# A change to a kernel

A Trainium2 kernel in Tile for eight cores. Each change is traced through the code before it is run; then its result is given, and at the end why.

## The inputs

From the reference program:

~~~python
kernel_name = 'mk_prb_d1_jaxref_r8_7e4c6c'
~~~

The reference program's inputs, by name, type and shape, before any split over the cores:

~~~text
L0_attn_hidden_states: bfloat16 [4, 1024, 128]
L0_attn_Wq: bfloat16 [1024, 128]
L0_attn_Wk: bfloat16 [1024, 128]
L0_attn_Wv: bfloat16 [1024, 128]
L0_attn_Wa: bfloat16 [16, 128]
L0_attn_ba: bfloat16 [16]
L0_attn_Wb: bfloat16 [16, 128]
L0_attn_bb: bfloat16 [16]
L0_attn_conv_q_w: bfloat16 [1024, 1, 4]
L0_attn_conv_q_b: bfloat16 [1024]
L0_attn_conv_k_w: bfloat16 [1024, 1, 4]
L0_attn_conv_k_b: bfloat16 [1024]
L0_attn_conv_v_w: bfloat16 [1024, 1, 4]
L0_attn_conv_v_b: bfloat16 [1024]
L0_attn_Wg: bfloat16 [1024, 128]
L0_attn_bg: bfloat16 [1024]
L0_attn_Wo: bfloat16 [128, 1024]
L0_ffn_gate_w: bfloat16 [128, 8]
L0_ffn_gate_b: bfloat16 [8]
L0_ffn_w1: bfloat16 [8, 128, 512]
L0_ffn_b1: bfloat16 [8, 512]
L0_ffn_w2: bfloat16 [8, 512, 128]
L0_ffn_b2: bfloat16 [8, 128]
~~~

## The kernel

This version passes the check below. Parts that the changes do not touch are left out, as marked.

~~~python
from concourse import mybir
import concourse.bass as bass
from concourse.kernels.custom_comms.mesh import tile_mesh_allgather_device
F32 = mybir.dt.float32
BF = mybir.dt.bfloat16
ALU = mybir.AluOpType
ACTF = mybir.ActivationFunctionType
AX = mybir.AxisListType
GROUP = [list(range(8))]
NEG = -30000.0
def input_shard_spec():
    b = ("core_a", "core_b")
# ... lines 13 to 24 left out
def bc(ap, shape):
    return ap.to_broadcast(shape)
def kernel(tc, ins, outs):
# ... lines 28 to 31 left out
    NT = 8
# ... lines 33 to 35 left out
    with st:
        P = lambda name, bufs=1: st.enter_context(tc.sbuf_pool(name=name, bufs=bufs))
        cst = P("cst")
        per = P("per")
        wk = P("wk", 2)
        w1p = P("w1p", 1)
        dr = st.enter_context(tc.tile_pool(name="dr", bufs=1, space=bass.MemoryType.DRAM))
        ps = st.enter_context(tc.psum_pool(name="ps", bufs=1))
        NB = {"n": 3, "s": 3, "g": 2}
# ... lines 45 to 51 stand in the diff
        cw = {}
        for n in ("k", "v", "q"):
            cw[n] = per.tile([128, 4, 4], BF, name="cw" + n)
            (nc.scalar if n == "k" else nc.gpsimd).dma_start(out=cw[n][:], in_=A[f"conv_{n}_w"].rearrange("(t p) o k -> p t (o k)", p=128))
        for n in ("k", "v", "q", "g"):
            wraw[n] = wrawt[:, "kvqg".index(n)]
            eng = nc.sync if n in "vg" else nc.scalar
            eng.dma_start(out=wraw[n], in_=A["W" + n].rearrange("(t p) d -> p t d", p=128))
        ones = cst.tile([128, 512], BF, name="ones")
        V.memset(ones[:], 1.0)
        ident = cst.tile([128, 128], BF, name="ident")
        G.affine_select(ident[:], ones[:, 0:128], pattern=[[-1, 128]], compare_op=ALU.is_equal, fill=0.0, base=0, channel_multiplier=1)
# ... lines 64 to 71 left out
        G.memset(brow[:], 0.0)
# ... lines 73 to 86 left out
        G.memset(mb2[:], 0.0)
# ... lines 88 to 94 left out
        G.memset(blk[:], 0.0)
        G.memset(blk[0:64, 0:64], 1.0)
        G.memset(blk[64:128, 64:128], 1.0)
        tri = cst.tile([128, 128], BF, name="tri")
# ... lines 99 to 105 left out
        def tab(cls, bi):
            if act["cls"] != cls:
                act["prev"], act["cur"], act["cls"] = act["cur"], [], cls
            for p in act["prev"]:
                tc.add_manual_dep(bi.ins, p.ins.name, mybir.DependencyInfo(mybir.DependencyClass.NoSync, mybir.DependencyReason.DATA), reason="act table phase")
            act["cur"].append(bi)
            return bi
        gates = {}
        def gate(key, bi):
            if key in gates:
                tc.add_manual_dep(bi.ins, gates[key].ins.name, mybir.DependencyInfo(mybir.DependencyClass.NoSync, mybir.DependencyReason.DATA), reason="order on one engine")
            return bi
        def rsqrt(dst, src, shape, nm):
            y = wk.tile(shape, F32, name="rs_y" + nm, bufs=1)
            t = wk.tile(shape, F32, name="rs_t" + nm, bufs=1)
            V.tensor_scalar(y[:].bitcast(mybir.dt.int32), src.bitcast(mybir.dt.int32), -0.5, 1597463007.0, ALU.mult, ALU.add)
            for it in range(2):
                V.tensor_tensor(t[:], y[:], y[:], ALU.mult)
                V.tensor_tensor(t[:], t[:], src, ALU.mult)
                V.tensor_scalar(t[:], t[:], -0.5, 1.5, ALU.mult, ALU.add)
                V.tensor_tensor(dst if it == 1 else y[:], y[:], t[:], ALU.mult)
# ... lines 127 to 130 left out
        mv = per.tile([128, NT, 2], F32, name="mv")
# ... lines 132 to 138 left out
        xn = per.tile([128, NT, 128], BF, name="xn", tag="xn")
        xnT = per.tile([128, 3 + 1024], BF, name="xnT")
        V.memset(xnT[:, 0:3], 0.0)
        xT = per.tile([128, 1024], BF, name="xT", tag="xn")
        for hf in range(2):
# ... lines 144 to 166 left out
        la = per.tile([128, NT, 8], BF, name="la")
        V.tensor_scalar(la[:], sp[:, :, 0:8], -1.0, None, ALU.mult)
        WTt = per.tile([128, 3, 4, 4, 128], BF, name="WTt", tag="wtt")
        WT = {}
        def wprep(n):
            WT[n] = WTt[:, "kvq".index(n)]
            for ct in range(4):
                dg = wk.tile([128, 4, 128], BF, name="dg", tag="KG", bufs=4)
                V.tensor_tensor(dg[:], bc(ident[:, None, :], [128, 4, 128]), bc(cw[n][:, ct, :, None], [128, 4, 128]), ALU.mult)
                pw = psum([128, 4, 128], F32, "n")
                T.matmul(pw[:], lhsT=wraw[n][:, ct, :], rhs=dg[:], start=True, stop=True)
                if n == "v" and ct % 2:
                    V.tensor_copy(WT[n][:, :, ct, :], pw[:])
                else:
                    S.copy(WT[n][:, :, ct, :], pw[:])
        wprep("k")
        wprep("v")
        bcol = per.tile([128, 2, 4], F32, name="bcol")
        G.tensor_copy(bcol[:], bcol_b[:])
        mb1 = per.tile([128, 4, 4], F32, name="mb1")
        G.tensor_copy(mb1[:], mb1b[:])
        pg = psum([128, 2, 64], F32, "g")
        T.matmul(pg[:, 0, :], lhsT=tri[:], rhs=la[:].rearrange("p n h -> p (n h)"), start=True, stop=True)
        T.matmul(pg[:, 1, :], lhsT=strl[:], rhs=la[:].rearrange("p n h -> p (n h)"), start=True, stop=True)
        gam = per.tile([128, 2, NT, 8], F32, name="gam")
        tab("e1", S.activation(gam[:].rearrange("p a n h -> p a (n h)"), pg[:], ACTF.Exp))
        sqb = per.tile([128, NT, 8], F32, name="sqb")
        tab("e1", S.activation(sqb[:], sp[:, :, 8:16], ACTF.Exp, scale=-0.5))
        Kr = per.tile([128, NT, 512], BF, name="Kr")
        Vr = per.tile([128, NT, 512], BF, name="Vr")
        KQT = per.tile([128, 2, 4, 1024], BF, name="KQT")
        GT = per.tile([128, 4, 1024], BF, name="GT", tag="gt")
        yg = GT
        Krv = Kr[:].rearrange("p n (h d) -> p n h d", h=8)
        Vrv = Vr[:].rearrange("p n (h d) -> p n h d", h=8)
        ss = per.tile([128, NT, 8], F32, name="ss")
        rho = per.tile([128, NT, 8], F32, name="rho")
# ... lines 204 to 210 left out
        X2f = [per.tile([128, 8, 128], BF, name=f"X2f{i}") for i in range(2)]
        WKTp = [per.tile([128, 2, 4, 128], BF, name=f"WKTp{i}") for i in range(3)]
        TT2f = [per.tile([128, 8, 128], BF, name=f"TT2f{i}") for i in range(3)]
# ... lines 214 to 220 stand in the diff
            return f"t{bof[n]}" if n == b[0] else f"x{b[0]}"
        def first(key, bi, done):
# ... lines 223 to 265 stand in the diff
        def sumsq(which, n, sq):
            pq = psum([128, 8, 64], F32, "gs"[1 - which])
# ... lines 268 to 278 stand in the diff
            for i in range(2):
                pe = psum([128, 512], F32, "g")
                T.matmul(pe[:], lhsT=strl[:], rhs=le[:, i * 4:i * 4 + 4, :], start=True, stop=False)
                T.matmul(pe[:], lhsT=ident[:], rhs=negm[:], start=False, stop=True)
                tab(cls, S.activation(E[:, i * 4:i * 4 + 4, :].rearrange("p a b -> p (a b)"), pe[:], ACTF.Exp))
            yield
        def prepG(n, cls):
            lx = wk.tile([128, 8, 64], BF, name="lx", bufs=1)
            gates[f"lx{n}"] = G.tensor_copy(lx[:], bc(la[:, n, :, None], [128, 8, 64]))
            pb = psum([128, 4, 128], F32, "g")
            for hp in range(4):
                T.matmul(pb[:, hp, :], lhsT=lx[:, 2 * hp:2 * hp + 2, :].rearrange("p r d -> p (r d)"), rhs=tri[:], start=True, stop=True)
            GBs[n] = wk.tile([128, 4, 128], BF, name="GB", tag="GB", bufs=4)
            tab(cls, S.activation(GBs[n][:], pb[:], ACTF.Exp))
            yield
        def prepA(n, tg):
            t0 = n * 128
            g0 = (n % 4) * 8
            E = Es[n]
            b = bof[n]
            pt = psum([128, 4, 128], BF, tg)
            for hp in range(4):
                T.transpose(pt[:, hp, :], Kr[:, n, hp * 128:hp * 128 + 128], ident[:])
            S.copy(KQT[:, 0, :, t0:t0 + 128], pt[:])
            yield
            for par in range(2):
# ... lines 305 to 321 stand in the diff
            g0 = (n % 4) * 8
            E, PT = Es[n], PTs[n // 4]
            for par in range(2):
                rows = slice(par * 64, par * 64 + 64)
                pm = psum([128, 4, 128], F32, tg)
                for hp in range(4):
                    T.matmul(pm[:, hp, :], lhsT=KQT[rows, 0, hp, t0:t0 + 128], rhs=KQT[rows, 1, hp, t0:t0 + 128], start=True, stop=True)
                S.copy(PT[:, g0 + par:g0 + 8:2, :], pm[:])
# ... lines 330 to 336 stand in the diff
            yield
            KG = wk.tile([128, 8, 64], BF, name="KG", tag="KG", bufs=4)
            Kt = wk.tile([128, 8, 64], BF, name="Kt", bufs=4)
            tl[n] = (KG, Kt)
# ... lines 341 to 346 stand in the diff
            cpt = cpts[b]
            Ad = wk.tile([128, 33, 32], BF, name="Ad", tag="AT", bufs=1)
            V.transpose(Ad[:, 0:32, :], cpt[:].rearrange("p g t -> p t g"))
            yield
            Td = wk.tile([128, 33, 32], BF, name="Td", bufs=1)
            Tf = Td[:].rearrange("p a b -> p (a b)")
            G.memset(Td[:], 0.0)
            G.memset(Tf[:, 0:1024:33], 1.0)
            def diag16(t):
                return t[:].rearrange("p a b -> p (a b)").rearrange("p (b x) -> p b x", b=2)[:, :, 0:512].rearrange("p b (t s) -> p b t s", s=32)
            Tv, Av = diag16(Td), diag16(Ad)
            for r in range(15):
                m, w = 15 - r, r + 1
                tmp = wk.tile([128, 2, 15, 16], BF, name="tmp", bufs=2)
                V.tensor_tensor(tmp[:, :, 0:m, 0:w], bc(Av[:, :, r + 1:16, r:r + 1], [128, 2, m, w]), bc(Tv[:, :, r:r + 1, 0:w], [128, 2, m, w]), ALU.mult)
                V.tensor_tensor(Tv[:, :, r + 1:16, 0:w], Tv[:, :, r + 1:16, 0:w], tmp[:, :, 0:m, 0:w], ALU.subtract)
                if r % 2:
                    yield
            Tc = wk.tile([128, 32, 32], BF, name="Tc", tag="cT", bufs=1)
            TTc = wk.tile([128, 32, 32], BF, name="TTc", tag="AT", bufs=1)
# ... lines 367 to 373 stand in the diff
                gates[f"t{b}"] = V.tensor_copy(TTe[r, gs, c0:c0 + 32], TTc[r, gs, :])
            for r, c0, c1 in qs:
                (S.copy if c1 else G.tensor_copy)(TTec[r, gs, c1:c1 + 32], TTc[r, gs, :])
            yield
        def newton(n):
            g0 = (n % 4) * 8
            Xc = wk.tile([128, 8, 64], BF, name="Xc", bufs=2)
            T1 = wk.tile([128, 8, 64], BF, name="T1c", bufs=2)
            TT1 = wk.tile([128, 8, 64], BF, name="TT1c", bufs=2)
            X, X2, TT2 = Xf[n % 2], X2f[n % 2], TT2f[n % 3]
# ... lines 384 to 388 left out
            i2 = bc(ident2[:, None, :], [128, 8, 64])
            a, tec, ttec, tte = AIT[:, g0:g0 + 8], Tec[:, g0:g0 + 8], TTec[:, g0:g0 + 8], TTe[:, g0:g0 + 8]
            lo, hi = slice(0, 64), slice(64, 128)
            pp = mm(a, tec)
            V.tensor_tensor(Xc[:], i2, pp[:], ALU.subtract)
            yield
            for q in (lo, hi):
                G.tensor_copy(X[q, :, q], Xc[q])
            pp = mm(tte, Xc)
            S.copy(T1[:], pp[:])
            yield
            pp = mm(a, T1)
            for q in (lo, hi):
                gates[f"x{n}"] = V.tensor_tensor(X2[q, :, q], bc(ident2[q, None, :], [64, 8, 64]), pp[q], ALU.subtract)
            pp = mm(X, ttec)
            S.copy(TT1[:], pp[:])
            yield
            pp = mm(X2, TT1)
            for q in (lo, hi):
                S.copy(TT2[q, :, q], pp[q])
            yield
            pw = psum([128, 4, 128], F32, "n")
            KG = tl[n][0]
            for par in range(2):
                for hp in range(4):
                    T.matmul(pw[par * 64:par * 64 + 64, hp, :], lhsT=KG[:, 2 * hp + par, :], rhs=TT2[:, 2 * hp + par, :], start=(hp == 0), stop=True, skip_group_check=True)
            WKT = WKTp[n % 3]
            for cp in range(2):
                q = slice(cp * 64, cp * 64 + 64)
                S.activation(WKT[:, cp, :, q], pw[:, :, q], ACTF.Copy, scale=-1.0)
            W2[n] = (WKT, TT2)
            yield
        def pair(ap):
            return ap.rearrange("p (h r) d -> p h (r d)", r=2)
        def scan(n):
            WKT, TT2 = W2[n]
            Kt, GB, PT = tl[n][1], GBs[n], PTs[n // 4]
            g0 = (n % 4) * 8
            t0 = n * 128
            U = wk.tile([128, 8, 64], BF, name="U", bufs=2)
            pu = psum([128, 8, 64], F32, "s")
            for h in range(8):
                T.matmul(pu[:, h, :], lhsT=TT2[:, h, :], rhs=Vrv[:, n, h, :], start=(h == 0), stop=False, skip_group_check=True)
            po = None
            first = True
            for cp in range(2):
                c = 2 * n + cp
                H0, H1 = Hbs[c % NH], Hbs[(c + 1) % NH]
# ... lines 437 to 443 stand in the diff
                yield
                if c < 15:
                    ph = psum([128, 4, 128], F32, "s")
                    for hp in range(4):
                        T.matmul(ph[:, hp, :], lhsT=dgm[:, hp, :], rhs=H0[:, hp, :], start=(hp == 0), stop=False, skip_group_check=True)
                    for hp in range(4):
                        T.matmul(ph[:, hp, :], lhsT=pair(Kt[rows])[:, hp], rhs=pair(U[rows])[:, hp], start=False, stop=True, skip_group_check=True)
                    V.tensor_tensor(H1[:], ph[:], bc(blk[:, None, :], [128, 4, 128]), ALU.mult)
                if po is None:
                    po = psum([128, 4, 128], F32, "s")
                for hp in range(4):
                    T.matmul(po[:, hp, cp * 64:cp * 64 + 64], lhsT=H0[:, hp, :], rhs=KQT[:, 0, hp, t0 + cp * 64:t0 + cp * 64 + 64], start=first, stop=False, skip_group_check=True)
                    first = False
                yield
            usq = wk.tile([128, 8, 64], BF, name="usq", bufs=1)
            S.activation(usq[:], pu[:], ACTF.Square)
            for hp in range(4):
                for par in range(2):
                    T.matmul(po[par * 64:par * 64 + 64, hp, :], lhsT=U[:, 2 * hp + par, :], rhs=PT[:, g0 + 2 * hp + par, :], start=False, stop=True, skip_group_check=True)
            V.tensor_tensor(yg[:, :, t0:t0 + 128], po[:], GT[:, :, t0:t0 + 128], ALU.mult)
            sumsq(0, n, usq)
            yield
        def sequential():
            for ct in range(4):
                for hf in range(2):
                    pq = psum([128, 512], F32, "g")
                    T.matmul(pq[:], lhsT=WgT[:, ct, :], rhs=xnT[:, 3 + hf * 512:3 + hf * 512 + 512], start=True, stop=True)
                    S.activation(GT[:, ct, hf * 512:hf * 512 + 512], pq[:], ACTF.Silu, bias=bcol[:, 1, ct:ct + 1])
# ... lines 472 to 474 left out
            aa = wk.tile([128, NT, 8], F32, name="aa", tag="sxy", bufs=1)
            S.activation(aa[:], sp[:, :, 0:8], ACTF.Exp, scale=-1.0)
            nc.sync.dma_start(out=ad[:, :].rearrange("(n p) h -> p n h", p=128), in_=aa[:])
            VT = KQT[:, 0]
            for n in range(NT):
                pt = psum([128, 4, 128], BF, "g")
                for hp in range(4):
                    T.transpose(pt[:, hp, :], KQT[:, 1, hp, n * 128:n * 128 + 128], ident[:])
                qs = wk.tile([128, 512], BF, name="qs", tag="ksq")
                V.tensor_copy(qs[:], pt[:].rearrange("p a b -> p (a b)"))
                nc.sync.dma_start(out=qd[n * 128:n * 128 + 128, :], in_=qs[:])
                nc.sync.dma_start(out=kd[n * 128:n * 128 + 128, :], in_=Kr[:, n, :])
                pt = psum([128, 4, 128], BF, "g")
                for hp in range(4):
                    T.transpose(pt[:, hp, :], Vr[:, n, hp * 128:hp * 128 + 128], ident[:])
# ... lines 490 to 493 left out
            with tc.For_i(0, 1024, 1) as t:
                kq = wk.tile([128, 2, 4, 64], BF, name="kq", tag="ksq")
                ab = wk.tile([128, 4], F32, name="ab", tag="ab", bufs=1)
                uu = wk.tile([128, 3, 4], F32, name="uu", tag="uu", bufs=1)
                for par in range(2):
                    r = slice(par * 64, par * 64 + 64)
                    for j, d in enumerate((kd, qd)):
                        nc.sync.dma_start(out=kq[r, j], in_=bc(d[bass.ds(t, 1), :].rearrange("o (h r d) -> o r h d", r=2, d=64)[:, par], [64, 4, 64]))
                    nc.sync.dma_start(out=ab[r, :], in_=bc(ad[bass.ds(t, 1), :].rearrange("o (h r) -> o r h", r=2)[:, par], [64, 4]))
                V.tensor_tensor(w, st_, kq[:, 0], ALU.mult)
                V.tensor_reduce(uu[:, 0], w, AX.X, ALU.add)
                V.tensor_tensor(uu[:, 0], uu[:, 0], ab[:], ALU.mult)
                V.tensor_tensor(uu[:, 1], VT[:, :, bass.ds(t, 1)].rearrange("p h o -> p (h o)"), uu[:, 0], ALU.subtract)
                V.tensor_tensor(st_, st_, bc(ab[:, :, None], [128, 4, 64]), ALU.mult)
                V.tensor_tensor(w, kq[:, 0], bc(uu[:, 1, :, None], [128, 4, 64]), ALU.mult)
                V.tensor_tensor(st_, st_, w, ALU.add)
                V.tensor_scalar(st_, st_, -5.0, 5.0, ALU.max, ALU.min)
                V.tensor_tensor(w, st_, kq[:, 1], ALU.mult)
                V.tensor_reduce(uu[:, 2], w, AX.X, ALU.add)
                V.tensor_tensor(yg[:, :, bass.ds(t, 1)], uu[:, 2, :, None], GT[:, :, bass.ds(t, 1)], ALU.mult)
        def drive(*gs):
            gs = [g if isinstance(g, tuple) else (g, 1) for g in gs]
            while gs:
                keep_ = []
                for g, k in gs:
                    alive = True
                    for _ in range(k):
                        if next(g, g) is g:
                            alive = False
                            break
                    if alive:
                        keep_.append((g, k))
                gs = keep_
        def pri(off, g):
            g = g() if callable(g) else g
            while True:
                with tc.high_priority(off):
                    if next(g, g) is g:
                        return
                yield
        def chain(*gs):
            for g in gs:
                yield from (g() if callable(g) else g)
        def both(n):
            gs = [newton(n), prepL(n)]
            while gs:
                gs = [g for g in gs if next(g, g) is not g]
                yield
# ... lines 542 to 549 stand in the diff
        utri = cst.tile([128, 128], BF, name="utri")
        G.affine_select(utri[:], ones[:, 0:128], pattern=[[1, 128]], compare_op=ALU.is_ge, fill=0.0, base=0, channel_multiplier=-1)
        srow = cst.tile([128, 2, 128], F32, name="srow")
        for i in range(2):
            G.affine_select(srow[:, i, :], ones[:, 0:128], pattern=[[0, 128]], compare_op=ALU.is_equal, fill=0.0, base=-(i * 64 + 63), channel_multiplier=1)
        ctab = cst.tile([128, 8, 10], F32, name="ctab")
        G.memset(ctab[:], 0.0)
        for b in range(1, 4):
            for r in range(0, 2 * b, 2):
                G.memset(ctab[:, 2 * b:2 * b + 2, r:r + 1], 1.0)
        for p in range(8):
# ... lines 561 to 568 stand in the diff
        for ct in range(4):
            T.transpose(pt[:, ct, :], wraw["g"][:, ct, :], ident[:])
            T.transpose(pt[:, 4 + ct, :], wo[:, ct, :], ident[:])
        V.tensor_copy(WgT[:], pt[:, 0:4, :])
# ... lines 573 to 575 left out
        for hf in range(2):
            pt = psum([128, 4, 128], BF, "s")
            for n4 in range(4):
                T.transpose(pt[:, n4, :], x[:, hf * 4 + n4, :], ident[:])
            gates["xT"] = V.tensor_copy(xT[:, hf * 512:hf * 512 + 512], pt[:].rearrange("p a b -> p (a b)"))
# ... lines 581 to 588 stand in the diff
                pf = psum([128, 512], F32, tg)
                T.matmul(pf[:], lhsT=mw1[:, e, f * 128:(f + 1) * 128], rhs=xnT[:, 3 + hf * 512:3 + hf * 512 + 512], start=True, stop=True)
                S.activation(hT[:, f, :], pf[:], ACTF.Relu, bias=mb1[:, e, f:f + 1])
                if f == 1:
                    yield
            yield
            po = psum([128, 4, 128], F32, tg)
            for t4 in range(4):
                for f in range(4):
                    T.matmul(po[:, t4, :], lhsT=hT[:, f, t4 * 128:(t4 + 1) * 128], rhs=mw2[:, e, f, :], start=(f == 0 and t4 == 0), stop=(f == 3), skip_group_check=True)
            for t4 in range(4):
                n = hf * 4 + t4
                V.scalar_tensor_tensor(acc[:, n, :], po[:, t4, :], wl[:, n, e:e + 1], acc[:, n, :], ALU.mult, ALU.add)
            yield
        def outproj(dst, n0, nn):
            po = psum([128, 4, 128], F32, "g")
            first = True
            for t4 in range(nn):
                n = n0 + t4
                T.matmul(po[:, t4, :], lhsT=wlT[:, n, :], rhs=mb2[:], start=first, stop=False, skip_group_check=True)
                first = False
                for hp in range(4):
                    T.matmul(po[:, t4, :], lhsT=yg[:, hp, n * 128:(n + 1) * 128], rhs=WoT[:, hp, :], start=False, stop=(hp == 3), skip_group_check=True)
            V.tensor_tensor(dst, po[:, 0:nn, :], acc[:, n0:n0 + nn, :], ALU.add)
        def exchange(part, every):
            tile_mesh_allgather_device(tc, every[:], part[:].rearrange("p n d -> p (n d)"), "R p f -> S p R f", replica_groups=GROUP)
        def finish(every, n0, nn):
            ev = every[:].rearrange("p (b h) (n d) -> p b h n d", h=2, d=128)
            for b in range(0, 4, 2):
                V.tensor_tensor(res[:, b:b + 2, n0:n0 + nn], ev[:, b:b + 2, 0], ev[:, b:b + 2, 1], ALU.add)
                for b_ in (b, b + 1):
                    (nc.sync, nc.scalar)[b_ % 2].dma_start(out=out[b_, n0 * 128:(n0 + nn) * 128].rearrange("(n p) d -> p n d", p=128), in_=res[:, b_, n0:n0 + nn])
        def routing():
            plg = psum([128, NT, 8], F32, "s")
            for n in range(NT):
                T.matmul(plg[:, n, :], lhsT=xT[:, n * 128:(n + 1) * 128], rhs=gw[:], start=(n == 0), stop=True, skip_group_check=True)
            pcs = psum([128, 2, 8], F32, "s")
# ... lines 626 to 635 stand in the diff
            mx = per.tile([128, NT, 8], F32, name="mx")
            for n in range(NT):
                V.max(mx[:, n, :], lg[:, n, :])
            sel = per.tile([128, NT, 8], BF, name="sel")
            V.tensor_tensor(sel[:], lg[:], bc(mx[:, :, 1:2], [128, NT, 8]), ALU.is_ge)
            pr = psum([128, NT + 1, 8], F32, "s")
            T.matmul(pr[:, 0:NT, :], lhsT=utri[:], rhs=sel[:], start=True, stop=False, skip_group_check=True)
            for m in range(NT):
                T.matmul(pr[:, m + 1:NT + 1, :], lhsT=ones[:, 0:128], rhs=bc(sel[:, m:m + 1, :], [128, NT - m, 8]), start=False, stop=(m == NT - 1), skip_group_check=True)
# ... lines 645 to 648 left out
            call = per.tile([128, 8, 8], F32, name="call")
            tile_mesh_allgather_device(tc, call[:], cnt[:], "R p f -> S p R f", replica_groups=GROUP)
            pre = wk.tile([128, 8, 8], F32, name="pre")
            V.tensor_tensor(pre[:], call[:], bc(csel[:, 0:8, None], [128, 8, 8]), ALU.mult)
            pfx = wk.tile([128, 8], F32, name="pfx")
            V.tensor_reduce(pfx[:], pre[:].rearrange("p r e -> p e r"), AX.X, ALU.add)
            V.tensor_tensor(rk[:, 0:NT, :], rk[:, 0:NT, :], bc(pfx[:, None, :], [128, NT, 8]), ALU.add)
            keep = wk.tile([128, NT, 8], F32, name="keep")
            V.tensor_scalar(keep[:], rk[:, 0:NT, :], 640.0, None, ALU.is_le)
# ... lines 658 to 667 stand in the diff
            V.tensor_tensor(ex[:], ex[:], bc(den[:, :, None], [128, NT, 8]), ALU.mult)
            wl2 = wk.tile([128, NT, 4], F32, name="wl2")
            V.tensor_scalar(wl[:], ex[:, :, 0:4], csel[:, 8:9], None, ALU.mult)
            V.tensor_scalar(wl2[:], ex[:, :, 4:8], csel[:, 9:10], None, ALU.mult)
            V.tensor_tensor(wl[:], wl[:], wl2[:], ALU.add)
            wlb = per.tile([128, NT, 4], BF, name="wlb")
            V.tensor_copy(wlb[:], wl[:])
            pt = psum([4, NT, 128], BF, "s")
            for n in range(NT):
# ... lines 677 to 699 stand in the diff
        evx = per.tile([128, 4096], BF, name="evx", tag="tte")
        ev1 = evx[:, 0:3072].rearrange("p (r f) -> p r f", r=8)
        ev2 = evx[:, 3072:4096].rearrange("p (r f) -> p r f", r=8)
        def send(part, ev, n0, nn):
            outproj(part[:], n0, nn)
            exchange(part, ev)
        def recv(ev, n0, nn):
            finish(ev, n0, nn)
# ... lines 708 to 714 stand in the diff
        recv(ev1, 4, 3)
        recv(ev2, 7, 1)
        pse = psum([128, 2, 128], F32, "g")
        pga = psum([128, 2, 64], F32, "g")
# ... lines 719 to 721 left out
        gend = wk.tile([128, 2, 8, 17], F32, name="gend", bufs=1)
        xend = wk.tile([128, 2, 8, 17], F32, name="xend", bufs=1)
        car = wk.tile([128, 2, 8, 17], F32, name="car", bufs=1)
# ... lines 725 to 730 left out
        V.tensor_tensor_scan(car[:].rearrange("p a h c -> p (a h c)"), gend[:].rearrange("p a h c -> p (a h c)"), xend[:].rearrange("p a h c -> p (a h c)"), 0.0, ALU.mult, ALU.add)
        sxy = wk.tile([128, 2, NT, 8], F32, name="sxy", bufs=1)
        for i in range(2):
            r = slice(i * 64, i * 64 + 64)
            for a in range(2):
                V.tensor_tensor(sxy[r, a], car[r, a, :, i:16:2].rearrange("p h n -> p n h"), gam[r, 0], ALU.mult)
        V.tensor_tensor(sxy[:], sxy[:], xy[:], ALU.add)
        okt = wk.tile([128, NT * 8], F32, name="okt", bufs=1)
        V.tensor_tensor(okt[:], sxy[:, 0].rearrange("p n h -> p (n h)"), sxy[:, 1].rearrange("p n h -> p (n h)"), ALU.mult)
        V.tensor_scalar(okt[:], okt[:], 4.95 * 4.95, None, ALU.is_le)
        okm = per.tile([128, 8], BF, name="okm", bufs=1)
        V.tensor_reduce(okm[:], okt[:].rearrange("p (n h) -> p h n", h=8), AX.X, ALU.min)
        okall = per.tile([128, 8, 8], BF, name="okall")
        tile_mesh_allgather_device(tc, okall[:], okm[:], "R p f -> S p R f", replica_groups=GROUP)
        okc = wk.tile([1, 1], F32, name="okc", bufs=1)
        pok = psum([1, 64], F32, "g")
        T.matmul(pok[:], lhsT=ones[:, 0:1], rhs=okall[:].rearrange("p a b -> p (a b)"), start=True, stop=True)
        V.tensor_reduce(okc[:], pok[:], AX.X, ALU.add)
        oki = wk.tile([1, 1], mybir.dt.int32, name="oki", bufs=1)
        V.tensor_copy(oki[:], okc[:])
        nok = nc.values_load(oki[0:1, 0:1], min_val=0, max_val=8192)
        with tc.If(nok < 8192):
            sequential()
            for a_ in ((part0, ev0, 0, 4), (part1, ev1, 4, 3), (part2, ev2, 7, 1)):
                send(*a_)
                recv(*a_[1:])
~~~

## The check

Each version is built for the chip and then run in the instruction-level simulator with its race detector on. The run must end, and the outputs must be finite and agree with the reference within bounds. A version can fail by a data race, a semaphore race, a deadlock, NaN or inf, wrong values, a read of memory that it has not written, or a refusal by the build. The simulator fills memory that was never written with NaN and refuses most reads of bytes that still belong to an earlier tile. Tile gives a tile its slot at its first write; tiles of one tag take their slots in the order in which the code first writes them, while other ready work may be reordered; a deadlock over slots is found when the kernel is built.

## Change 1, to the kernel above

~~~diff
--- before.py
+++ after.py
@@ -45,7 +45,7 @@
         def psum(shape, dt=F32, tag="g"):
             return ps.tile(shape, dt, name="ps_" + tag, tag=tag, bufs=NB[tag])
         V, S, G, T = nc.vector, nc.scalar, nc.gpsimd, nc.tensor
-        x = per.tile([128, NT, 128], BF, name="x")
+        x = per.tile([128, NT, 128], BF, name="x", tag="x")
         nc.sync.dma_start(out=x[:], in_=A["hidden_states"][0].rearrange("(n p) d -> p n d", p=128))
         wrawt = per.tile([128, 4, 4, 128], BF, name="wrawt", tag="wraw")
         wraw = {}
@@ -214,7 +214,7 @@
         AIT = per.tile([128, 32, 128], BF, name="AIT")
         PTs = [per.tile([128, 32, 128], BF, name="PT0", tag="pt0"), None]
         Es, GBs, tl, W2, cpts = {}, {}, {}, {}, {}
-        BATCH = ((0, 1), (2, 3, 4, 5), (6, 7))
+        BATCH = ((0, 1), (2, 3), (4, 5, 6, 7))
         bof = {n: i for i, b in enumerate(BATCH) for n in b}
         def lkey(n):
             b = BATCH[bof[n]]
@@ -223,43 +223,47 @@
             if not done:
                 gate(key, bi)
             return True
-        def proj_kv(n, tg="n"):
+        def proj_kv(n, tg="n", cls="s1"):
             d = n < 2
             for j, w in enumerate(("k", "v")):
                 pk = psum([128, 512], F32, tg)
                 for k in range(4):
-                    d = first("pk", T.matmul(pk[:], lhsT=xnT[:, n * 128 + k:n * 128 + k + 128], rhs=WT[w][:, k, :, :], start=(k == 0), stop=False), d)
+                    d = first("pk1", T.matmul(pk[:], lhsT=xnT[:, n * 128 + k:n * 128 + k + 128], rhs=WT[w][:, k, :, :], start=(k == 0), stop=False), d)
                 T.matmul(pk[:], lhsT=ones[:, 0:128], rhs=brow[:, j, :], start=False, stop=True)
-                tab("s0", S.activation((Kr, Vr)[j][:, n, :], pk[:], ACTF.Silu))
+                tab(cls, S.activation((Kr, Vr)[j][:, n, :], pk[:], ACTF.Silu))
                 yield
         def proj_q(hf, tg="n"):
             d = False
             for ct in range(4):
                 pq = psum([128, 512], F32, tg)
                 for k in range(4):
-                    d = first("pk", T.matmul(pq[:], lhsT=WT["q"][:, k, ct, :], rhs=xnT[:, hf * 512 + k:hf * 512 + k + 512], start=(k == 0), stop=(k == 3)), d)
-                tab("s0", S.activation(KQT[:, 1, ct, hf * 512:hf * 512 + 512], pq[:], ACTF.Silu, bias=bcol[:, 0, ct:ct + 1]))
+                    d = first("pk1", T.matmul(pq[:], lhsT=WT["q"][:, k, ct, :], rhs=xnT[:, hf * 512 + k:hf * 512 + k + 512], start=(k == 0), stop=(k == 3)), d)
+                tab("s1", S.activation(KQT[:, 1, ct, hf * 512:hf * 512 + 512], pq[:], ACTF.Silu, bias=bcol[:, 0, ct:ct + 1]))
                 yield
         def proj_g(tg="n"):
             d = False
             for ct in range(4):
                 for hf in range(2):
                     pq = psum([128, 512], F32, tg)
-                    d = first("pk", T.matmul(pq[:], lhsT=WgT[:, ct, :], rhs=xnT[:, 3 + hf * 512:3 + hf * 512 + 512], start=True, stop=True), d)
-                    tab("s0", S.activation(GT[:, ct, hf * 512:hf * 512 + 512], pq[:], ACTF.Silu, bias=bcol[:, 1, ct:ct + 1]))
+                    d = first("pk1", T.matmul(pq[:], lhsT=WgT[:, ct, :], rhs=xnT[:, 3 + hf * 512:3 + hf * 512 + 512], start=True, stop=True), d)
+                    tab("s1", S.activation(GT[:, ct, hf * 512:hf * 512 + 512], pq[:], ACTF.Silu, bias=bcol[:, 1, ct:ct + 1]))
                     yield
         def ssq(n):
-            key = ("none", "none", "t0", "t0", "t0", "t0", "x1", "x1")[n]
-            ksq = wk.tile([128, 512], BF, name="ksq")
-            if n < 4:
-                S.activation(ksq[:], Kr[:, n], ACTF.Square)
-            else:
-                G.tensor_tensor(ksq[:], Kr[:, n], Kr[:, n], ALU.mult)
-            gate(key, V.tensor_reduce(ss[:, n], ksq[:].rearrange("p (h d) -> p h d", h=8), AX.X, ALU.add))
-            V.tensor_scalar(ss[:, n], ss[:, n], 1e-24, None, ALU.max)
-            rsqrt(rho[:, n], ss[:, n], [128, 8], "k")
-            V.tensor_tensor(rho[:, n], rho[:, n], sqb[:, n], ALU.mult)
-            scale(V, Krv[:, n], Krv[:, n], rho[:, n])
+            eng = G if 2 <= n < 6 else V
+            two = slice(n, n + 2)
+            for m in (n, n + 1):
+                ksq = wk.tile([128, 512], BF, name="ksq")
+                if n < 4:
+                    S.activation(ksq[:], Kr[:, m], ACTF.Square)
+                else:
+                    G.tensor_tensor(ksq[:], Kr[:, m], Kr[:, m], ALU.mult)
+                (V.tensor_reduce(ss[:, m], ksq[:].rearrange("p (h d) -> p h d", h=8), AX.X, ALU.add))
+                yield
+            V.tensor_scalar(ss[:, two], ss[:, two], 1e-24, None, ALU.max)
+            rsqrt(rho[:, two], ss[:, two], [128, 2, 8], "k")
+            V.tensor_tensor(rho[:, two], rho[:, two], sqb[:, two], ALU.mult)
+            for m in (n, n + 1):
+                scale(eng, Krv[:, m], Krv[:, m], rho[:, m])
             yield
         def scale(eng, dst, src, sc):
             return eng.tensor_tensor(dst, src, bc(sc[:, :, None], [128, 8, 64]), ALU.mult)
@@ -268,11 +272,16 @@
             for h in range(8):
                 T.matmul(pq[:, h, :], lhsT=Es[n][:, h, :], rhs=sq[:, h, :], start=(h == 0), stop=True, skip_group_check=True)
             V.tensor_reduce(xy[:, which, n, :], pq[:], AX.X, ALU.max)
+        les = {}
+        def prepEl(n):
+            les[n] = le = wk.tile([128, 8, 128], BF, name="le", bufs=2)
+            gates[f"le{n}"] = (V if n in (1, 3, 5) else G).tensor_tensor(le[:], bc(tri[:, None, :], [128, 8, 128]), bc(la[:, n, :, None], [128, 8, 128]), ALU.mult)
         def prepE(n, cls):
-            le = wk.tile([128, 8, 128], BF, name="le", bufs=2)
-            gates[f"le{n}"] = (V if n in (1, 3) else G).tensor_tensor(le[:], bc(tri[:, None, :], [128, 8, 128]), bc(la[:, n, :, None], [128, 8, 128]), ALU.mult)
+            if n not in les:
+                prepEl(n)
+            le = les[n]
             if n in (4, 5):
-                E = wtb[:, 32 + (n - 4) * 8:40 + (n - 4) * 8, :]
+                E = per.tile([128, 8, 128], BF, name=f"E{n}", tag=("x", "xn")[n - 4])
             else:
                 E = wk.tile([128, 8, 128], BF, name="E", bufs=4)
             Es[n] = E
@@ -305,17 +314,17 @@
                 rows = slice(par * 64, par * 64 + 64)
                 pm = psum([128, 4, 128], F32, tg)
                 for hp in range(4):
-                    gates["pk" if n < 2 else "pk1"] = T.matmul(pm[:, hp, :], lhsT=KQT[rows, 0, hp, t0:t0 + 128], rhs=KQT[rows, 0, hp, t0:t0 + 128], start=True, stop=True)
+                    gates[f"pk{n}"] = T.matmul(pm[:, hp, :], lhsT=KQT[rows, 0, hp, t0:t0 + 128], rhs=KQT[rows, 0, hp, t0:t0 + 128], start=True, stop=True)
                 V.tensor_tensor(AIT[:, g0 + par:g0 + 8:2, :], pm[:], E[:, par:8:2, :], ALU.mult)
                 yield
             if n == BATCH[b][0]:
                 cpts[b] = wk.tile([128, 32, 32], BF, name="cpt", tag="cT", bufs=1)
-                if b != 1:
-                    G.memset(cpts[b][:, 16 - 8 * b:32 - 8 * b, :], 0.0)
+                if b < 2:
+                    G.memset(cpts[b][:, 16 - 16 * b:32 - 16 * b, :], 0.0)
             for q in range(4):
                 r = slice(q * 32, q * 32 + 32)
-                V.tensor_copy(cpts[b][r, g0:g0 + 8, :], AIT[r, g0:g0 + 8, q * 32:q * 32 + 32])
-            G.affine_select(AIT[:, g0:g0 + 8, :], AIT[:, g0:g0 + 8, :], pattern=[[0, 8], [-1, 128]], compare_op=ALU.not_equal, fill=1.0, base=0, channel_multiplier=1)
+                gates[f"cp{n}"] = V.tensor_copy(cpts[b][r, g0:g0 + 8, :], AIT[r, g0:g0 + 8, q * 32:q * 32 + 32])
+            gates[f"as{n}"] = G.affine_select(AIT[:, g0:g0 + 8, :], AIT[:, g0:g0 + 8, :], pattern=[[0, 8], [-1, 128]], compare_op=ALU.not_equal, fill=1.0, base=0, channel_multiplier=1)
             yield
         def prepP(n, tg):
             t0 = n * 128
@@ -330,7 +339,6 @@
                 G.tensor_tensor(PT[:, g0 + par:g0 + 8:2, :], PT[:, g0 + par:g0 + 8:2, :], E[:, par:8:2, :], ALU.mult)
                 yield
         def prepL(n):
-            t0 = n * 128
             ksq = wk.tile([128, 8, 64], BF, name="ksq")
             gate(lkey(n), V.tensor_tensor(ksq[:], Krv[:, n], Krv[:, n], ALU.mult))
             sumsq(1, n, ksq)
@@ -341,6 +349,9 @@
             scale(G, KG[:], Krv[:, n], gam[:, 0, n])
             gate(lkey(n), scale(V, Vrv[:, n], Vrv[:, n], sqb[:, n]))
             scale(G, Kt[:], Krv[:, n], gam[:, 1, n])
+            yield
+        def prepM(n):
+            t0 = n * 128
             gate(lkey(n), V.tensor_tensor(KQT[:, 0, :, t0:t0 + 128], KQT[:, 1, :, t0:t0 + 128], GBs[n][:], ALU.mult))
             yield
         def t16(b):
@@ -367,7 +378,7 @@
             V.transpose(Tc[:].rearrange("p g s -> p s g"), Td[:, 0:32, :].rearrange("p t s -> p s t"))
             V.transpose(TTc[:].rearrange("p g t -> p t g"), Td[:, 0:32, :])
             qs = [(slice(q * 32, q * 32 + 32), q * 32, (q % 2) * 32) for q in range(4)]
-            gs = (slice(0, 16), slice(0, 32), slice(16, 32))[b]
+            gs = (slice(0, 16), slice(16, 32), slice(0, 32))[b]
             for r, c0, c1 in qs:
                 V.tensor_copy(Tec[r, gs, c1:c1 + 32], Tc[r, gs, :])
             for r, c0, c1 in qs:
@@ -437,7 +448,7 @@
                 rows = slice(cp * 64, cp * 64 + 64)
                 if c < 15:
                     dgm = wk.tile([128, 4, 128], BF, name="dgm", bufs=3)
-                    gate("lx3", G.tensor_tensor(dgm[:], bc(ident[:, None, :], [128, 4, 128]), bc(GB[:, :, cp * 64 + 63:cp * 64 + 64], [128, 4, 128]), ALU.mult))
+                    gate("as1", G.tensor_tensor(dgm[:], bc(ident[:, None, :], [128, 4, 128]), bc(GB[:, :, cp * 64 + 63:cp * 64 + 64], [128, 4, 128]), ALU.mult))
                 for hp in range(4):
                     T.matmul(pair(pu)[:, hp, :], lhsT=WKT[:, cp, hp, :], rhs=H0[:, hp, :], start=False, stop=True, skip_group_check=True)
                 S.copy(U[rows, :, :], pu[rows, :, :])
@@ -542,8 +553,9 @@
         def call(f, *a):
             f(*a)
             yield
-        drive(chain(*[g(n, "e1") for n in range(4) for g in (prepE, prepG)]))
-        wprep("q")
+        drive(chain(prepE(0, "e1"), prepE(1, "e1")))
+        for n in (2, 3):
+            prepEl(n)
         ident2 = cst.tile([128, 64], F32, name="ident2")
         for q in (0, 64):
             G.tensor_scalar(ident2[q:q + 64, :], ident[q:q + 64, q:q + 64], 2.0, None, ALU.mult)
@@ -561,8 +573,7 @@
             G.memset(ctab[:, p:p + 1, 8 + p % 2:9 + p % 2], 1.0)
         G.memset(Hbs[0][:], 0.0)
         for tz in [TTe, Tec, TTec] + Xf + X2f + TT2f + WKTp:
-            gate("lx3", G.memset(tz[:].bitcast(F32), 0.0))
-        kv = [proj_kv(n) for n in range(4)]
+            gate("le2", G.memset(tz[:].bitcast(F32), 0.0))
         WgT = per.tile([128, 4, 128], BF, name="WgT")
         WoT = per.tile([128, 4, 128], BF, name="WoT")
         pt = psum([128, 8, 128], BF, "s")
@@ -581,8 +592,6 @@
         wl = per.tile([128, NT, 4], F32, name="wl")
         wlT = per.tile([128, NT, 128], BF, name="wlT")
         gate("le1", V.memset(wlT[:], 0.0))
-        acc = per.tile([128, NT, 128], F32, name="acc", tag="wraw")
-        gate("le3", V.tensor_scalar(acc[:], x[:], 0.5, None, ALU.mult))
         def moe(hf, e, tg="n"):
             hT = wk.tile([128, 4, 512], BF, name="hT", bufs=1)
             for f in range(4):
@@ -626,10 +635,10 @@
             T.matmul(pcs[:, 0, :], lhsT=ones[:, 0:128], rhs=gw[:], start=True, stop=True, skip_group_check=True)
             T.matmul(pcs[:, 1, :], lhsT=ones[0:1, 0:128], rhs=gb[:], start=False, stop=True, skip_group_check=True)
             csb = wk.tile([128, 2, 8], F32, name="csb")
-            gate("le3", V.tensor_copy(csb[:], pcs[:]))
+            gate("le1", V.tensor_copy(csb[:], pcs[:]))
             lg = per.tile([128, NT, 8], F32, name="lg")
             t8 = wk.tile([128, NT, 8], F32, name="t8")
-            gate("le3", V.tensor_tensor(t8[:], bc(mv[:, :, 0:1], [128, NT, 8]), bc(csb[:, 0:1, :], [128, NT, 8]), ALU.mult))
+            gate("le1", V.tensor_tensor(t8[:], bc(mv[:, :, 0:1], [128, NT, 8]), bc(csb[:, 0:1, :], [128, NT, 8]), ALU.mult))
             V.tensor_tensor(lg[:], plg[:], t8[:], ALU.subtract)
             V.tensor_tensor(lg[:], lg[:], bc(rstd[:, :, None], [128, NT, 8]), ALU.mult)
             V.tensor_tensor(lg[:], lg[:], bc(csb[:, 1:2, :], [128, NT, 8]), ALU.add)
@@ -658,10 +667,10 @@
             V.tensor_tensor(keep[:], keep[:], sel[:], ALU.mult)
             ex = wk.tile([128, NT, 8], F32, name="ex")
             V.tensor_tensor(ex[:], lg[:], bc(mx[:, :, 0:1], [128, NT, 8]), ALU.subtract)
-            tab("e1", S.activation(ex[:], ex[:], ACTF.Exp))
+            tab("e1b", S.activation(ex[:], ex[:], ACTF.Exp))
             den = wk.tile([128, NT], F32, name="den")
             V.tensor_tensor(den[:], mx[:, :, 1], mx[:, :, 0], ALU.subtract)
-            tab("e1", S.activation(den[:], den[:], ACTF.Exp))
+            tab("e1b", S.activation(den[:], den[:], ACTF.Exp))
             V.tensor_scalar(den[:], den[:], 1.0, None, ALU.add)
             V.reciprocal(den[:], den[:])
             V.tensor_tensor(ex[:], ex[:], keep[:], ALU.mult)
@@ -677,23 +686,29 @@
                 T.transpose(pt[:, n, :], wlb[:, n, :], ident[:])
             V.tensor_copy(wlT[0:4], pt[:])
             yield
+        drive(chain(proj_kv(0, cls="s0"), proj_kv(1, cls="s0")))
+        drive(pri(300, chain(ssq(0), prepA(0, "g"), prepA(1, "g"))))
+        drive(pri(1000, t16(0)))
         drive(routing())
-        drive(chain(kv[0], ssq(0), kv[1], ssq(1), prepA(0, "g"), prepA(1, "g")))
-        drive(pri(1000, t16(0)))
-        drive(pri(-600, chain(kv[2], ssq(2), kv[3], ssq(3), proj_q(0), proj_kv(4, "s"), ssq(4), proj_kv(5, "s"), ssq(5), prepP(0, "g"), prepP(1, "g"), proj_q(1, "s"), proj_kv(6, "s"), proj_kv(7, "s"), proj_g("s"))))
-        wtb = per.tile([128, 48, 128], BF, name="wtb", tag="wtt")
+        drive(chain(prepE(2, "e1b"), prepE(3, "e1b"), *[prepG(n, "e1b") for n in range(4)]))
+        wprep("q")
+        drive(chain(proj_kv(2), proj_kv(3), ssq(2), proj_q(0)))
+        acc = per.tile([128, NT, 128], F32, name="acc", tag="wraw")
+        gate("cp1", V.tensor_scalar(acc[:], x[:], 0.5, None, ALU.mult))
+        drive(chain(pri(1000, both(0)), both(1)), (chain(prepA(2, "g"), prepA(3, "g")), 2))
+        drive(pri(1000, t16(1)))
+        drive(chain(prepP(0, "s"), prepP(1, "s"), prepM(0), prepM(1)))
+        drive(chain(lambda: scan(0), lambda: scan(1)), chain(prepP(2, "g"), prepP(3, "g")))
+        drive(pri(-300, chain(proj_kv(4, "n"), proj_kv(5, "n"), ssq(4), proj_kv(6, "n"), proj_kv(7, "n"), ssq(6), proj_q(1, "n"), proj_g("n"))))
+        wtb = per.tile([128, 32, 128], BF, name="wtb", tag="wtt")
         PTs[1] = wtb[:, 0:32, :]
-        drive(pri(1000, both(0)))
-        drive(chain(both(1)), (chain(prepA(2, "g"), prepA(3, "g"), prepE(4, "e2"), prepE(5, "e2"), prepA(4, "g"), prepA(5, "g")), 2))
-        drive(pri(1000, t16(1)))
-        drive(chain(lambda: scan(0), lambda: scan(1)), chain(*[prepP(n, "g") for n in range(2, 6)]))
-        drive(pri(-1500, chain(ssq(6), ssq(7), prepE(6, "e2"), prepG(4, "e2"), prepE(7, "e2"), prepG(5, "e2"), moe(0, 0, "n"), moe(0, 1, "n"))))
-        drive(pri(1000, both(2)))
+        drive(pri(1000, chain(both(2), prepM(2))))
         part0 = per.tile([128, 4, 128], BF, name="part0")
-        drive(chain(*[(lambda n=n: scan(n)) for n in range(2, 6)]),
-              (chain(both(3), prepA(6, "g"), prepA(7, "g"), both(4), pri(1000, t16(2)), prepG(6, "e2"), both(5), prepG(7, "e2"), prepP(6, "g"), prepP(7, "g")), 4))
-        drive(pri(-1000, chain(moe(0, 2), moe(0, 3), call(lambda: outproj(part0[:], 0, 4)), *[moe(1, e) for e in range(4)])))
-        drive(pri(1000, both(6)))
+        drive(chain(*[(lambda n=n: scan(n)) for n in range(2, 4)]),
+              (chain(both(3), prepM(3), *[g for n in range(4, 8) for g in (prepE(n, "e2"), prepA(n, "g"))], pri(1000, t16(2))), 3))
+        drive(chain(*[prepG(n, "e2") for n in range(4, 8)], *[prepP(n, "g") for n in range(4, 8)]))
+        drive(pri(-1000, chain(moe(0, 0), moe(0, 1), moe(0, 2), moe(0, 3), call(lambda: outproj(part0[:], 0, 4)), *[moe(1, e) for e in range(4)])))
+        drive(pri(1000, chain(both(4), prepM(4))))
         part1 = per.tile([128, 3, 128], BF, name="part1")
         part2 = per.tile([128, 1, 128], BF, name="part2")
         ev0 = per.tile([128, 8, 512], BF, name="ev0", tag="pt0")
@@ -708,7 +723,9 @@
         def early():
             exchange(part0, ev0)
             yield
-        drive(chain(lambda: scan(6)), chain(both(7)), chain(early()))
+        drive(chain(*[(lambda n=n: scan(n)) for n in range(4, 7)]),
+              (chain(*[g for n in range(5, 8) for g in (both(n), prepM(n))]), 2),
+              chain(early()))
         res = per.tile([128, 4, NT, 128], BF, name="res", tag="mw")
         drive((lambda: scan(7))(), call(send, part1, ev1, 4, 3), call(recv, ev0, 0, 4))
         send(part2, ev2, 7, 1)
~~~

### Trace

1. Hunks in order.
 - `x` gets tag "x".
 - `BATCH` becomes (0,1),(2,3),(4,5,6,7).
 - `proj_kv` takes a `cls`. The gates of the projections become "pk1", and the q and g activations move to class "s1".
 - `ssq(n)` now handles n and n+1, with `rsqrt` tiles of [128,2,8].
 - `prepEl` is split out of `prepE` (tag `le`, 2 slots). E4 and E5 move to tags "x" and "xn".
 - `prepA` gets the gate names `pk{n}`, `cp{n}` and `as{n}`, and a new `cpt` memset range.
 - `prepM` is split from `prepL`.
 - `t16` gets new `gs` slices.
 - `dgm` is gated on "as1", the tz memsets on "le2", and the csb and t8 operations on "le1".
 - `acc` moves later, and routing's exponentials become "e1b".
 - `wtb` shrinks to 32 groups.
 - The whole driver order is rewritten, and the calls of `proj_g`, `proj_q`, `moe` and `scan` move.

2. Batches. For b=0, `g0` is 0 and 8, and the memset covers 16:32. For b=1, `g0` is 16 and 24, and the memset covers 0:16. For b=2, `g0` is 0, 8, 16 and 24, so all 32 groups are copied and no memset is needed. The slices `(slice(0, 16), slice(16, 32), slice(0, 32))[b]` match these ranges. Every group of `cpt` has a writer before `V.transpose(Ad[:, 0:32, :], ...)`.

3. Gates. `gates["pk1"]` is a TensorE matmul from `prepA(1)`, and its users are TensorE matmuls. "as1" is a GpSimd instruction and gates the GpSimd `dgm`. "le2" is on GpSimd, since n=2 is not in (1, 3, 5), and gates GpSimd memsets. "le1" and "cp1" are on VectorE and gate VectorE operations. Each key is set earlier in the code than its use, so these edges close no cycle.

4. `le`, 2 slots. le0 and le1 are read inside `prepE(0)` and `prepE(1)`. Only then does `for n in (2, 3): prepEl(n)` write le2 and le3, which `prepE(2)` and `prepE(3)` read before le4 exists. There is no slot cycle.

5. Does E4 in tag "x" overwrite an `x` still needed? The last printed read of `x` is `acc = 0.5 * x`, coded before `prepE(4)`. E5 follows xT, whose last printed read is in `routing`, also earlier. Both are 8·128·2 = 2048 bytes, the size of the tiles they replace. `acc` itself takes "wraw" after `wprep("q")` and after the transposes of `wraw["g"]`. These hold on the printed lines.

6. E, 4 slots: tiles 0, 1, 2, 3, 6, 7. E6 needs E0 free. Its last reader is `sumsq(0, 0, usq)` in `scan(0)`, coded before `prepE(6)`; E7 and `scan(1)` are alike. GB4 likewise needs `scan(0)`, which is coded earlier.

7. `ssq` operands. `ss[:, two]`, `sqb[:, two]` and `rho[:, two]` are all [128,2,8], like the `rsqrt` tiles. `scale(G, ...)` touches SBUF only, so the GpSimd restriction on PSUM is not met. `ssq(0)`, `ssq(2)`, `ssq(4)` and `ssq(6)` each run after the projections of both their tiles.

8. AIT reuse. `prepA(4)` writes groups 0:8, read by `newton(0)` earlier. `prepA(7)` writes 24:32, read by `newton(3)`, and `both(3)` heads that same chain. `t16(2)` overwrites `Tec`, `TTec` and `TTe` after `both(3)` as well.

9. The last interleave. `scan` has 5 yields, so `scan(5)` starts in round 6 and `scan(6)` in round 11. From the printed lines `both` yields 6 times and `prepM` once, at 2 steps per round. `W2[5]` is set at step 5 (round 3), `W2[6]` at step 12 (round 6). `newton(7)` writes `TT2f[1]` at step 18 (round 9), after `scan(4)` finished with it in round 5. Lines 384 to 388 are left out; a yield there would shift these counts. On the printed lines the lookups and the reuse are in order.

10. `prepM` overwrites `KQT[:, 0]`, which `prepP` still needs as k. `prepP(0)` and `prepP(1)` precede `prepM(0)` and `prepM(1)`. `prepP(2)` and `prepP(3)` precede `prepM(2)`. `prepP(4..7)` precede `prepM(4)`. The q half for tiles 0 to 3 comes from `proj_q(0)`, and for 4 to 7 from `proj_q(1)`, each before its `prepP`.

11. Who writes GT before `scan` reads it? The read is `V.tensor_tensor(yg[:, :, t0:t0 + 128], po[:], GT[:, :, t0:t0 + 128], ALU.mult)`, with `yg = GT`. The writer is `proj_g`: `S.activation(GT[:, ct, hf * 512:hf * 512 + 512], pq[:], ACTF.Silu, ...)`. Before the change, `proj_g("s")` ended the chain coded ahead of `both(0)` and of every scan.

12. After the change the driver reads, in code order:
 - `drive(chain(proj_kv(2), proj_kv(3), ssq(2), proj_q(0)))`, with no `proj_g`;
 - `both(0)`, `both(1)`, `t16(1)`, then `prepP` and `prepM` of 0 and 1;
 - `drive(chain(lambda: scan(0), lambda: scan(1)), ...)`;
 - only then `drive(pri(-300, chain(..., proj_q(1, "n"), proj_g("n"))))`.

 `drive` exhausts its generators before returning, so `scan(0)` and `scan(1)` are fully coded before the first `proj_g` instruction. The other printed writer of GT is in `sequential()`, at the end.

13. Could scheduling repair the order? Tile derives its dependencies from code order. The scan's access to GT[:, :, 0:128] comes first, and the Silu writing the same columns becomes a later write ordered after it. The priority of -300 cannot put it in front.

14. First trip, n=0: t0=0, reading 128 columns of each of GT's four [1024] rows. No printed line has written them; the multiply is itself the tile's first write. The operand is therefore unwritten memory, or bytes of an earlier tile if a hidden line shares tag "gt". Trip n=1 reads columns 128:256 the same way. For n=2 to 7 the scan comes after `proj_g` and is sound.

15. Consequence further on. `proj_g` then overwrites yg columns 0:256 with the plain gate, so `outproj(part0[:], 0, 4)` would use the gate without the scan output for tiles 0 and 1. Even with harmless initial bytes those rows would be wrong.

16. Remaining places. `moe(0, e)` precedes `outproj` for part0, and `moe(1, e)` precedes the sends. `ev0` takes PT0's slot after `scan(3)`. `wtb` takes WTt's slot after `proj_q(1)` and `proj_kv(7)`, and its 8192 bytes are under WTt's 12288. None of these meets an earlier fault.

17. Weighing. The GT read in `scan(0)` is certain on every schedule and comes before the wrong values of step 15. NaN from the fill is the same fault seen later. The forecast is a failure by reading memory not yet written, at the gating multiply of `scan(0)`.

Verdict before the run: it reads memory that it has not written, or goes out of bounds (chance of passing: 3 in 100).

### Result

The version read memory that it had not written, or went out of bounds.

~~~text
concourse.bass_interp.WorkerFailure: Worker process crashed during simulation: 1 (exit code 1), 2 (exit code 1), 3 (exit code 1), 4 (exit code 1), 5 (exit code 1), 6 (exit code 1), 7 (exit code 1), 8 (exit code 1)
Worker 1 raised RuntimeError: Attempt to read data for sbuf tensor GT_324 (id: 57) accessed memory that's uninitialized
(The other workers' errors are in this exception's `raised`, and on stderr.)
~~~

## Trying a fix

Steps 11 to 14 found it: the message's uninitialized sbuf tensor GT_324 is GT, read by scan(0)'s gating multiply before proj_g writes it, on all 8 workers. The moved proj_g("n") set it off. A repair must code proj_g before scan(0), which also prevents step 15's overwrite of yg.

~~~diff
--- before.py
+++ after.py
@@ -699,6 +699,7 @@
         drive(pri(1000, t16(1)))
         drive(chain(prepP(0, "s"), prepP(1, "s"), prepM(0), prepM(1)))
+        drive(pri(-300, proj_g("n")))
         drive(chain(lambda: scan(0), lambda: scan(1)), chain(prepP(2, "g"), prepP(3, "g")))
-        drive(pri(-300, chain(proj_kv(4, "n"), proj_kv(5, "n"), ssq(4), proj_kv(6, "n"), proj_kv(7, "n"), ssq(6), proj_q(1, "n"), proj_g("n"))))
+        drive(pri(-300, chain(proj_kv(4, "n"), proj_kv(5, "n"), ssq(4), proj_kv(6, "n"), proj_kv(7, "n"), ssq(6), proj_q(1, "n"))))
         wtb = per.tile([128, 32, 128], BF, name="wtb", tag="wtt")
         PTs[1] = wtb[:, 0:32, :]
~~~

All of GT is written by eight Silu activations before any scan multiplies it, so Tile orders the read after the write and nothing overwrites yg later. The activations stay in class "s1", and "pk1" already exists. Each "n" PSUM tile is evacuated before the next, so no new slot cycle appears and no tile is added. The remaining risk is a second fault in the rewritten driver order or in a left-out line, hidden by the early crash. Chance of passing: 85 in 100.

The patched version passed the check.

The passing run reported, on the paths that it executed, no unwritten read with `proj_g` coded ahead of `scan(0)` and no second failure hidden by the order; the patched version was not run on a chip. The patch cures the fault and keeps the rest of the new driver. It gives up the late place of the gate projection. Three wordings are too strong. "on all 8 workers": all eight crashed, but the GT error is printed for Worker 1 alone. "A repair must code proj_g before scan(0)": the `hf` = 0 Silus would do for `scan(0)` and `scan(1)`. "nothing overwrites yg later": `sequential()` rewrites it in its arm.

## Why change 1 failed

The rule that decides the case is that the gate must be written in code order before its first use, because Tile takes its dependencies from that order. It follows from the code and Tile's tracking. Before the change, the drive that ended in `proj_g("s")` was exhausted ahead of every scan, and that protected these lines. A chip would be harmed: by the code, tiles 0 and 1 multiply by leftover bytes, and `outproj` then uses the bare gate there (not run).

The trace in hindsight. The forecast was right. Steps 11 to 14 decided it. One phrase is false: step 12 says "The other printed writer of GT is in `sequential()`", but the multiply in `scan` also writes GT through `yg`, as step 14 itself states. The counts of step 9 hold: 5 yields in `scan`, 6 in `both`, step 18 in round 9. Its phrase that `scan(4)` finished with `TT2f[1]` in round 5 is false: the printed reads of `TT2` in `scan` all stand before its first yield, so in round 1, and round 5 is only where the last code of `scan(4)` is written. The order it concludes holds all the same. The byte sizes 2048, 8192 and 12288 hold too. Step 9 rests partly on left-out lines, as it says. Step 14's alternative of an earlier tile's bytes is settled by the message. The overwrite of step 15 was never reached in the failing run; the patched version lacks it, since there `proj_g` precedes the scans.

To carry over. When a driver is reordered, list for each moved producer every consumer now coded before it; where the result aliases its input, as `yg = GT`, a late producer also overwrites finished results.
